# A change to a kernel

A Trainium2 kernel in Tile for eight cores. Each change is traced through the code before it is run; then its result is given, and at the end why.

## The reference

~~~python
import numpy as np
import jax
import jax.numpy as jnp
def _softmax(x, axis=-1):
    return jax.nn.softmax(x, axis=axis)
def _gelu(x):
    return jax.nn.gelu(x, approximate=True)
def _silu(x):
    return jax.nn.silu(x)
def _sigmoid(x):
    return jax.nn.sigmoid(x)
def _layernorm(x, axis=-1, eps=1e-05):
    m = jnp.mean(x, axis=axis, keepdims=True)
    v = jnp.var(x, axis=axis, keepdims=True)
    return (x - m) / jnp.sqrt(v + eps)
def _scatter_add(tgt, idx, src, axis=0):
    return tgt.at[idx].add(src)
def _segment_sum(src, seg, n):
    return jax.ops.segment_sum(src, seg, n)
kernel_name = 'mk_flamingo_gated_d1_seqx_r4_7d5304'
def setup_float32(seed: int=0):
    np.random.seed(seed)
    _w = jnp.asarray
    def _rec_inputs():
        import jax
        import jax.numpy as jnp
        _rk = jax.random.key(0)
        x = -0.0002928 + 1 * jax.random.normal(jax.random.fold_in(_rk, 1), (16, 128, 256), jnp.float32)
        _lenS = 128 - jax.random.randint(jax.random.fold_in(_rk, 7), (16,), 0, max(1, 128 // 4) + 1, jnp.int32)
        _lenS2 = 128 - jax.random.randint(jax.random.fold_in(_rk, 8), (16,), 0, max(1, 128 // 4) + 1, jnp.int32)
        _ctx_1024P = jax.random.normal(jax.random.fold_in(_rk, 11), (16, 16, 256), jnp.float32)
        _ctx_1024c = jax.random.dirichlet(jax.random.fold_in(_rk, 511), 0.3 * jnp.ones((16,), jnp.float32), (16, 128))
        _ctx_1024t = jnp.einsum('bsk,bkd->bsd', _ctx_1024c, _ctx_1024P)
        _ctx_1024t = _ctx_1024t * jax.lax.rsqrt(jnp.mean(jnp.square(_ctx_1024t)) + 1e-12) * 0.953939
        ctx_1024 = -1.39393e-06 + 0.999914 * (_ctx_1024t + 0.3 * jax.random.normal(jax.random.fold_in(_rk, 611), (16, 128, 256), jnp.float32))
        _g = jax.random.normal(jax.random.fold_in(_rk, 9001), (2, 1), jnp.float32)
        _g = jnp.sign(_g) * jnp.maximum(jnp.abs(_g), 1.0) + (_g == 0) * 1.0
        g_xattn = _g[0]
        g_ffn = _g[1]
        return (x, ctx_1024, g_xattn, g_ffn)
    x, ctx_1024, g_xattn, g_ffn = _rec_inputs()
    def _L0_xattn_setup():
        import jax, jax.numpy as jnp
        import numpy as np
        NUM_HEADS = 16
        key = jax.random.key(0)
        ks = jax.random.split(key, 8)
        B, S, E = (2, 512, 256)
        std = 0.02
        return {'q': jax.random.normal(ks[0], (B, S, E), dtype=jnp.float32), 'k': jax.random.normal(ks[1], (B, S, E), dtype=jnp.float32), 'v': jax.random.normal(ks[2], (B, S, E), dtype=jnp.float32), 'Wq': jax.random.normal(ks[3], (E, E), dtype=jnp.float32) * std, 'Wk': jax.random.normal(ks[4], (E, E), dtype=jnp.float32) * std, 'Wv': jax.random.normal(ks[5], (E, E), dtype=jnp.float32) * std, 'Wo': jax.random.normal(ks[6], (E, E), dtype=jnp.float32) * std, 'bo': jnp.zeros((E,), dtype=jnp.float32)}
    _L0_xattn_all = _L0_xattn_setup()
    _L0_xattn_in = {k: v for k, v in _L0_xattn_all.items() if k in ('Wq', 'Wk', 'Wv', 'Wo', 'bo')}
    del _L0_xattn_all
    def _L0_ffn_setup():
        import jax, jax.numpy as jnp
        import numpy as np
        DM = 256
        NEXPERTS = 32
        EXPERTSETS = 4
        EXPERTSIZE = 32
        BATCH, SEQ = (4, 512)
        key = jax.random.key(0)
        k0, k1, k2, k3 = jax.random.split(key, 4)
        scale = 0.02
        x = jax.random.normal(k0, (BATCH, SEQ, DM), jnp.float32)
        controller = jax.random.normal(k1, (DM, NEXPERTS, EXPERTSETS), jnp.float32) * scale
        f1 = jax.random.normal(k2, (DM, NEXPERTS, EXPERTSETS, EXPERTSIZE), jnp.float32) * scale
        bias = jnp.zeros((NEXPERTS, EXPERTSETS, EXPERTSIZE), jnp.float32)
        f2 = jax.random.normal(k3, (NEXPERTS, EXPERTSETS, EXPERTSIZE, DM), jnp.float32) * scale
        return {'x': x, 'controller': controller, 'f1': f1, 'bias': bias, 'f2': f2}
    _L0_ffn_all = _L0_ffn_setup()
    _L0_ffn_in = {k: v for k, v in _L0_ffn_all.items() if k in ('controller', 'f1', 'bias', 'f2')}
    del _L0_ffn_all
    return {'x': x, 'ctx_1024': ctx_1024, 'g_xattn': g_xattn, 'g_ffn': g_ffn, 'L0_xattn_Wq': _L0_xattn_in['Wq'], 'L0_xattn_Wk': _L0_xattn_in['Wk'], 'L0_xattn_Wv': _L0_xattn_in['Wv'], 'L0_xattn_Wo': _L0_xattn_in['Wo'], 'L0_xattn_bo': _L0_xattn_in['bo'], 'L0_ffn_controller': _L0_ffn_in['controller'], 'L0_ffn_f1': _L0_ffn_in['f1'], 'L0_ffn_bias': _L0_ffn_in['bias'], 'L0_ffn_f2': _L0_ffn_in['f2']}
def reference_float32(x, ctx_1024, g_xattn, g_ffn, L0_xattn_Wq, L0_xattn_Wk, L0_xattn_Wv, L0_xattn_Wo, L0_xattn_bo, L0_ffn_controller, L0_ffn_f1, L0_ffn_bias, L0_ffn_f2):
    import jax
    import jax.numpy as jnp
    def _L0_xattn_ref(q, k, v, Wq, Wk, Wv, Wo, bo):
        import jax, jax.numpy as jnp
        import numpy as np
        NUM_HEADS = 16
        B, S, E = q.shape
        H = NUM_HEADS
        D = E // H
        Q = (q @ Wq.T).reshape(B, S, H, D).transpose(0, 2, 1, 3)
        K = (k @ Wk.T).reshape(B, S, H, D).transpose(0, 2, 1, 3)
        V = (v @ Wv.T).reshape(B, S, H, D).transpose(0, 2, 1, 3)
        scores = jnp.einsum('bhsd,bhtd->bhst', Q, K)
        causal = jnp.tril(jnp.ones((S, S), dtype=bool))
        scores = jnp.where(causal, scores, -jnp.inf)
        scores = scores / np.sqrt(D).astype(np.float32)
        attn = jax.nn.softmax(scores, axis=-1)
        out = jnp.einsum('bhst,bhtd->bhsd', attn, V)
        out = out.transpose(0, 2, 1, 3).reshape(B, S, E)
        return out @ Wo.T + bo
    def _L0_ffn_ref(x, controller, f1, bias, f2):
        import jax, jax.numpy as jnp
        import numpy as np
        DM = 256
        NEXPERTS = 32
        EXPERTSETS = 4
        EXPERTSIZE = 32
        BATCH, SEQ = (4, 512)
        B, L, d = x.shape
        t = controller.shape[1]
        g = L // t
        grouped = x.reshape(B, g, t, d)
        logits = jnp.einsum('bgtd,des->bgtes', grouped, controller)
        tie = jnp.linspace(0.0, 1e-06, t, dtype=logits.dtype).reshape(t, 1, 1)
        logits = logits + tie
        perm = (logits == jnp.max(logits, axis=-3, keepdims=True)).astype(x.dtype)
        perm = jax.lax.stop_gradient(perm)
        dispatched = jnp.einsum('bgtd,bgtes->bgesd', grouped, perm)
        inner = jax.nn.relu(jnp.einsum('bgesd,desf->bgesf', dispatched, f1) + bias)
        intermediate = jnp.einsum('bgesf,esfd->bgesd', inner, f2)
        out = jnp.einsum('bgesd,bgtes->bgtd', intermediate, perm)
        return out.reshape(B, L, d)
    x = x + jnp.tanh(g_xattn[0]) * _L0_xattn_ref(_layernorm(x, axis=-1), ctx_1024, ctx_1024, L0_xattn_Wq, L0_xattn_Wk, L0_xattn_Wv, L0_xattn_Wo, L0_xattn_bo)
    x = x + jnp.tanh(g_ffn[0]) * _L0_ffn_ref(_layernorm(x, axis=-1), L0_ffn_controller, L0_ffn_f1, L0_ffn_bias, L0_ffn_f2)
    return x
_drawn_inputs = setup_float32
def setup_float32(seed=0):
    import zlib
    import numpy as np
    out = dict(_drawn_inputs(seed))
    spreads = {'L0_xattn_bo': (0.0, 0.1), 'L0_ffn_bias': (0.0, 0.553)}
    factors = {'L0_xattn_Wq': 8.0, 'L0_xattn_Wk': 8.0}
    for name, (base, spread) in spreads.items():
        noise = np.random.default_rng([zlib.crc32(name.encode()), seed]).standard_normal(out[name].shape)
        drawn = base * np.exp(spread * noise) if base else spread * noise
        out[name] = jnp.asarray(drawn.astype(out[name].dtype))
    for name, factor in factors.items():
        out[name] = (out[name] * factor).astype(out[name].dtype)
    return out
def setup_inputs():
    return {k: jnp.asarray(v).astype(jnp.bfloat16) for k, v in setup_float32(0).items()}
def reference(**inputs):
    out = reference_float32(**{k: v.astype(jnp.float32) for k, v in inputs.items()})
    return jax.tree.map(lambda v: v.astype(jnp.bfloat16), out)
~~~

## The kernel

This version passes the check below.

~~~python
from contextlib import ExitStack
import ml_dtypes
import numpy as np
from concourse import bass, mybir
from concourse.libnrt import get_dma_mask_from_physical, logical_to_physical_core_id
BF = mybir.dt.bfloat16
F32 = mybir.dt.float32
ALU = mybir.AluOpType
ACTF = mybir.ActivationFunctionType
AX = mybir.AxisListType
NEG = -1e30
def input_shard_spec():
    a = ("core_a", "core_b", "hbm")
    return {"x": (a, None, None), "ctx_1024": (a, None, None)}
def _consts():
    p = np.arange(128)
    q = np.arange(128)
    c2 = {}
    es_of = (p // 32) * 8 + (p % 32) % 8
    rep = np.zeros((128, 4, 128))
    for s in range(4):
        rep[s * 32 + es_of, s, p] = 1.0
    c2["rep"] = rep.reshape(128, 512)
    c2["gx"] = (((p % 32) // 8)[:, None] == (q // 32)[None, :]).astype(np.float32)
    t3 = np.zeros((128, 32), np.float32)
    rest = np.linspace(0.0, 1e-6, 32, dtype=np.float32)
    for k in range(3):
        part = rest.astype(ml_dtypes.bfloat16).astype(np.float32)
        t3[k] = part
        rest = rest - part
    c2["tie"] = t3
    return c2
def _pack(c):
    offs, o = {}, 0
    for k in c:
        offs[k] = (o, o + c[k].shape[1])
        o += c[k].shape[1]
    return np.concatenate(list(c.values()), axis=1).astype(np.float32).astype(ml_dtypes.bfloat16), offs, o
def kernel(tc, ins, outs):
    nc = tc.nc
    out = outs[0]
    c2 = _consts()
    a2, o2, n2 = _pack(c2)
    d2 = nc.inline_tensor(a2, name="cst2")
    with ExitStack() as es:
        sb = es.enter_context(tc.sbuf_pool(name="sb", bufs=1))
        wk = es.enter_context(tc.sbuf_pool(name="wk", bufs=2))
        ps = es.enter_context(tc.psum_pool(name="ps", bufs=2))
        es.enter_context(tc.manual_schedule())
        def pt(tag, shape, dt=F32):
            return ps.tile(shape, dt, name=f"p{tag}", tag=tag, bufs=2)
        x_sb = sb.tile([128, 2, 256], BF, name="x_sb")
        ctx_sb = sb.tile([128, 2, 256], BF, name="ctx_sb")
        wn = {k: sb.tile([128, 2, 256], BF, name=f"{k}_n") for k in ("Wq", "Wk")}
        wT = {k: sb.tile([128, 2, 256], BF, name=f"{k}_T") for k in ("Wv", "Wo")}
        cs2 = sb.tile([128, n2], BF, name="cs2")
        ctl = sb.tile([128, 2, 128], BF, name="ctl")
        bnp = sb.tile([128, 128], BF, name="bnp")
        g2 = sb.tile([128, 2], BF, name="g2")
        bop = sb.tile([128, 256], BF, name="bop")
        f1 = sb.tile([128, 2, 4096], BF, name="f1_sb")
        f2 = sb.tile([128, 32, 256], BF, name="f2_sb")
        dma = nc.sync.dma_start
        warm = sb.tile([128, 512], BF, name="warm")
        nc.vector.memset(warm[:], 0.0)
        nc.vector.memset(bnp[:], 0.0)
        nc.vector.memset(bop[:], 0.0)
        def wload(k):
            dma(out=wn[k][:], in_=ins[f"L0_xattn_{k}"][:, :].rearrange("(a p) d -> p a d", p=128))
        nc.scalar.preload_act_table_set("natural_log_exp_and_others")
        dma(out=x_sb[:, 0, :], in_=ins["x"][0, :, :])
        wload("Wk")
        dma(out=x_sb[:, 1, :], in_=ins["x"][1, :, :])
        dma(out=ctx_sb[:], in_=ins["ctx_1024"][:, :, :].rearrange("b t d -> t b d"))
        wload("Wq")
        for k in ("Wv", "Wo"):
            nc.sync.dma_start_transpose(out=wT[k][:], in_=ins[f"L0_xattn_{k}"][:, :])
        dma(out=g2[:, 0:1], in_=ins["g_xattn"][:].unsqueeze(0).to_broadcast([128, 1]))
        dma(out=g2[:, 1:2], in_=ins["g_ffn"][:].unsqueeze(0).to_broadcast([128, 1]))
        dma(out=bnp[0:32, :], in_=ins["L0_ffn_bias"][:, :, :].rearrange("e s f -> (e s f)").rearrange("(b p) -> b p", p=128))
        dma(out=bop[0:1, :], in_=ins["L0_xattn_bo"][:].unsqueeze(0))
        dma(out=cs2[:], in_=d2[:, :])
        dma(out=ctl[:], in_=ins["L0_ffn_controller"][:, :, :].rearrange("(a p) e s -> p a (e s)", p=128))
        f1r = ins["L0_ffn_f1"][:, :, :, :].rearrange("(a p) e s f -> p a (e s f)", p=128)
        f2r = ins["L0_ffn_f2"][:, :, :, :].rearrange("e s f d -> (e s f) d").rearrange("(b p) d -> p b d", p=128)
        for h in range(2):
            dma(out=f1[:, :, 2048 * h : 2048 * h + 2048], in_=f1r[:, :, 2048 * h : 2048 * h + 2048])
        for h in range(4):
            dma(out=f2[:, 8 * h : 8 * h + 8, :], in_=f2r[:, 8 * h : 8 * h + 8, :])
        def C(k):
            a, b = o2[k]
            return cs2[:, a:b]
        W4 = {}
        for k in ("Wk", "Wq"):
            W4[k] = sb.tile([128, 2, 16, 32], BF, name=f"{k}_4")
            nc.vector.memset(W4[k][:, :, :, 16:32], 0.0)
        epst = sb.tile([128, 1], F32, name="epst")
        nc.gpsimd.memset(epst[:], 1e-5)
        ones = sb.tile([128, 128], BF, name="ones")
        nc.gpsimd.memset(ones[:], 1.0)
        ident_t = sb.tile([128, 128], BF, name="ident")
        nc.gpsimd.affine_select(
            out=ident_t[:], in_=ones[:], pattern=[[-1, 128]], compare_op=ALU.is_equal, fill=0.0, base=0, channel_multiplier=1
        )
        ident = ident_t[:]
        mqk = sb.tile([128, 128], BF, name="mqk")
        nc.gpsimd.affine_select(
            out=mqk[:], in_=warm[:, 0:128], pattern=[[-1, 128]], compare_op=ALU.is_ge, fill=NEG, base=0, channel_multiplier=1
        )
        mkq = sb.tile([128, 128], BF, name="mkq")
        nc.gpsimd.affine_select(
            out=mkq[:], in_=warm[:, 0:128], pattern=[[1, 128]], compare_op=ALU.is_ge, fill=NEG, base=0, channel_multiplier=-1
        )
        nmx, ibd, pmX = [], [], []
        for n in ("nmx0", "nmx1"):
            t = sb.tile([128, 4, 128], BF, name=n)
            nc.gpsimd.memset(t[:], 0.0)
            nmx.append(t)
        vaug = sb.tile([128, 2, 16, 17], BF, name="vaug")
        nc.gpsimd.memset(vaug[:, :, :, 16:17], 1.0)
        every = [sb.tile([128, 8, 256], BF, name=f"every{b}") for b in range(2)]
        onesrow = sb.tile([128, 1], F32, name="onesrow")
        nc.vector.tensor_reduce(out=onesrow[:], in_=ident_t[:, 16::32], axis=AX.X, op=ALU.max)
        def ln_stats(src):
            st = wk.tile([128, 6], F32, name="st")
            nc.vector.bn_stats(out=st[:], in_=src)
            mv = wk.tile([128, 2], F32, name="mv")
            nc.vector.bn_aggr(out=mv[:], in_=st[:])
            return mv
        def ln_rstd(mv):
            ve = wk.tile([128, 1], F32, name="ve")
            nc.scalar.activation(out=ve[:], in_=mv[:, 1:2], func=ACTF.Ln, bias=epst[:])
            rs = wk.tile([128, 1], F32, name="rs")
            nc.scalar.activation(out=rs[:], in_=ve[:], func=ACTF.Exp, scale=-0.5)
            return mv, rs
        def ln_norm(src, dst, mv, rs):
            nc.vector.tensor_scalar(
                out=dst, in0=src, scalar1=mv[:, 0:1], scalar2=rs[:], op0=ALU.subtract, op1=ALU.mult
            )
        T = {}
        causal = {"S": mqk, "ST": mkq}
        def fill(tag, n, cols=512):
            w = pt(tag, [128, 512])
            for _ in range(n):
                nc.tensor.matmul(out=w[:, 0:cols], lhsT=warm[:, 0:128], rhs=warm[:, 0:cols], start=True, stop=True, skip_group_check=True)
        def masks(key, b, slots, tag):
            for i in slots:
                T[key, b, i] = pt(tag, [128, 4, 128])
                nc.tensor.matmul(
                    out=T[key, b, i][:],
                    lhsT=ident,
                    rhs=causal[key][:].unsqueeze(1).to_broadcast([128, 4, 128]),
                    start=True,
                    stop=False,
                    skip_group_check=True,
                )
        xln = sb.tile([128, 2, 256], BF, name="xln")
        kT = [sb.tile([128, 4, 128], BF, name=f"kT{b}") for b in range(2)]
        qT = [sb.tile([128, 4, 128], BF, name=f"qT{b}") for b in range(2)]
        xT = [sb.tile([128, 2, 128], BF, name=f"xT{b}") for b in range(2)]
        ctxT = [sb.tile([128, 2, 128], BF, name=f"ctxT{b}") for b in range(2)]
        copy = {"act": nc.scalar.copy, "dve": nc.vector.tensor_copy}
        def wtrans(k, tag):
            for ch in range(2):
                tp = pt(tag, [128, 256], BF)
                for et in range(2):
                    nc.tensor.transpose(
                        out=tp[:, et * 128 : et * 128 + 128], in_=wn[k][:, et, ch * 128 : ch * 128 + 128], identity=ident
                    )
                copy["dve" if ch else "act"](out=W4[k][:, ch, :, 0:16], in_=tp[:].rearrange("p (g r) -> p g r", r=16))
        def trans(dst, src, tag, eng):
            tp = pt(tag, [128, 2, 128], BF)
            for ch in range(2):
                nc.tensor.transpose(out=tp[:, ch, :], in_=src[:, ch * 128 : ch * 128 + 128], identity=ident)
            copy[eng](out=dst[:], in_=tp[:])
        def proj(k, src, vs, tag):
            p = pt(tag, [128, len(vs), 128])
            for n, v in enumerate(vs):
                for ch in range(2):
                    nc.tensor.matmul(
                        out=p[:, n, :],
                        lhsT=W4[k][:, ch, 4 * v : 4 * v + 4, :].rearrange("p g r -> p (g r)"),
                        rhs=src[:, ch, :],
                        start=ch == 0,
                        stop=ch == 1,
                        skip_group_check=True,
                    )
            return p
        def kproj(b, vs, tag, eng):
            p = proj("Wk", ctxT[b], vs, tag)
            o = kT[b][:, vs[0] : vs[-1] + 1, :]
            if eng == "act":
                nc.scalar.activation(out=o, in_=p[:], func=ACTF.Identity, bias=onesrow[:])
            else:
                nc.vector.tensor_scalar(out=o, in0=p[:], scalar1=onesrow[:], scalar2=None, op0=ALU.add)
        def qproj(b, vs, tag, eng):
            p = proj("Wq", xT[b], vs, tag)
            copy[eng](out=qT[b][:, vs[0] : vs[-1] + 1, :], in_=p[:])
        def vproj(b):
            p = pt("m", [128, 256])
            for ch in range(2):
                nc.tensor.matmul(out=p[:], lhsT=ctxT[b][:, ch, :], rhs=wT["Wv"][:, ch, :], start=ch == 0, stop=ch == 1)
            nc.scalar.copy(out=vaug[:, b, :, 0:16], in_=p[:].rearrange("p (h d) -> p h d", h=16))
        def scores(b, slots, vs=(0, 1, 2, 3)):
            for v in vs:
                for i in slots:
                    r = slice(32 * i, 32 * i + 17)
                    nc.tensor.matmul(
                        out=T["S", b, i][:, v, :], lhsT=qT[b][r, v, :], rhs=kT[b][r, v, :], start=False, stop=True, skip_group_check=True
                    )
        def rowmax(b, i):
            nc.vector.tensor_reduce(out=nmx[b][:, :, 32 * i + 16], in_=T["S", b, i][:], axis=AX.X, op=ALU.max, negate=True)
        qT2 = [sb.tile([128, 4, 128], BF, name=f"qTm{b}") for b in range(2)]
        def addmax0(b):
            T["am", b] = pt("m", [128, 4, 128])
            nc.tensor.matmul(out=T["am", b][:], lhsT=ident, rhs=qT[b][:], start=True, stop=False, skip_group_check=True)
        def addmax(b, eng):
            p = T["am", b]
            for v in range(4):
                nc.tensor.matmul(out=p[:, v, :], lhsT=nmx[b][:, v, :], rhs=ident, start=False, stop=True, skip_group_check=True)
            copy[eng](out=qT2[b][:], in_=p[:])
        def scoresT(b, slots, bare=None):
            for i in slots:
                if ("ST", b, i) not in T:
                    T["ST", b, i] = pt(bare, [128, 4, 128])
                    T["bare", b, i] = True
            for v in range(4):
                for i in slots:
                    r = slice(32 * i, 32 * i + 17)
                    nc.tensor.matmul(
                        out=T["ST", b, i][:, v, :], lhsT=kT[b][r, v, :], rhs=qT2[b][r, v, :], start=("bare", b, i) in T, stop=True, skip_group_check=True
                    )
        def expo(b, i):
            pT = wk.tile([128, 4, 128], BF, name="pT", bufs=8)
            nc.scalar.activation(out=pT[:], in_=T["ST", b, i][:], func=ACTF.Exp, scale=0.25)
            if ("bare", b, i) in T:
                pm = wk.tile([128, 4, 128], BF, name="pm", bufs=4)
                nc.gpsimd.affine_select(
                    out=pm[:], in_=pT[:], pattern=[[0, 4], [1, 128]], compare_op=ALU.is_ge, fill=0.0, base=0, channel_multiplier=-1
                )
                pT = pm
            T["p", b, i] = pT
        def pv(b, slots):
            if ("po", b) not in T:
                T["po", b] = pt("m", [128, 16, 17])
            for i in slots:
                for v in range(4):
                    h = 4 * v + i
                    nc.tensor.matmul(
                        out=T["po", b][:, h, :], lhsT=T["p", b, i][:, v, :], rhs=vaug[:, b, h, :], start=True, stop=True, skip_group_check=True
                    )
        def o_norm(b):
            po = T["po", b]
            rec = wk.tile([128, 16], F32, name="rec")
            nc.vector.reciprocal(out=rec[:], in_=po[:, :, 16])
            on = wk.tile([128, 16, 16], BF, name="on")
            nc.vector.tensor_tensor(
                out=on[:], in0=po[:, :, 0:16], in1=rec[:].unsqueeze(2).to_broadcast([128, 16, 16]), op=ALU.mult
            )
            T["on", b] = on[:].rearrange("p h d -> p (h d)")
        def o_trans(b, eng):
            tp = pt("C", [128, 2, 128], BF)
            for ch in range(2):
                nc.tensor.transpose(out=tp[:, ch, :], in_=T["on", b][:, ch * 128 : ch * 128 + 128], identity=ident)
            oT = wk.tile([128, 2, 128], BF, name="oT")
            copy[eng](out=oT[:], in_=tp[:])
            T["oT", b] = oT
        def o_bias(b):
            p = pt("C", [128, 256])
            nc.tensor.matmul(out=p[:], lhsT=ones[:], rhs=bop[:], start=True, stop=False, skip_group_check=True)
            T["wo", b] = p
        def o_proj(b):
            for ch in range(2):
                nc.tensor.matmul(
                    out=T["wo", b][:], lhsT=T["oT", b][:, ch, :], rhs=wT["Wo"][:, ch, :], start=False, stop=ch == 1, skip_group_check=True
                )
        def f_x1(b):
            x1 = wk.tile([128, 256], F32, name="x1")
            nc.vector.scalar_tensor_tensor(
                out=x1[:], in0=T["wo", b][:], scalar=tg[:, 0:1], in1=x_sb[:, b, :], op0=ALU.mult, op1=ALU.add
            )
            T["x1", b] = x1
        ob = sb.tile([128, 2, 256], BF, name="ob")
        dT = sb.tile([128, 2, 2, 2, 4, 64], BF, name="dT")
        def f_stats(b):
            T["mv", b] = ln_stats(T["x1", b][:])
        def f_rstd(b):
            T["mv", b] = ln_rstd(T["mv", b])
        def f_norm(b):
            xl = wk.tile([128, 256], BF, name="xl")
            ln_norm(T["x1", b][:], xl[:], *T["mv", b])
            T["xl", b] = xl
        def f_xlT(b):
            tp = pt("A", [128, 2, 128], BF)
            for ch in range(2):
                nc.tensor.transpose(out=tp[:, ch, :], in_=T["xl", b][:, ch * 128 : ch * 128 + 128], identity=ident)
            xlT = wk.tile([128, 2, 128], BF, name="xlT")
            nc.scalar.copy(out=xlT[:], in_=tp[:])
            T["xlT", b] = xlT
        def f_tie(b):
            pl = pt("m", [128, 4, 32])
            nc.tensor.matmul(
                out=pl[:], lhsT=ones[:], rhs=C("tie").unsqueeze(1).to_broadcast([128, 4, 32]), start=True, stop=False, skip_group_check=True
            )
            T["pl", b] = pl
        def f_logits(b):
            for ch in range(2):
                nc.tensor.matmul(
                    out=T["pl", b][:], lhsT=ctl[:, ch, :], rhs=T["xlT", b][:, ch, :], start=False, stop=ch == 1, skip_group_check=True
                )
        def f_mx(b):
            T["mx", b] = wk.tile([128, 4], F32, name="mx")
            nc.vector.tensor_reduce(out=T["mx", b][:], in_=T["pl", b][:], axis=AX.X, op=ALU.max)
        def f_eq(b):
            pl, mx = T["pl", b], T["mx", b]
            pm = pmX[b][:].rearrange("p g t -> p (g t)")
            diag = bass.AP(tensor=pm.tensor, offset=pm.offset, ap=[list(pm.ap[0]), [160, 4], [1, 32]])
            nc.vector.tensor_tensor(out=diag, in0=pl[:], in1=mx[:].unsqueeze(2).to_broadcast([128, 4, 32]), op=ALU.is_equal)
            T["diag", b] = diag
        def f_perm(b):
            pbd = wk.tile([128, 4, 128], BF, name="pbd")
            tp = pt("A", [128, 4, 128], BF)
            for g in range(4):
                nc.tensor.transpose(out=tp[:, g, :], in_=pmX[b][:, g, :], identity=ident)
            nc.vector.tensor_copy(out=pbd[:], in_=tp[:])
            T["pbd", b] = pbd
        def f_dispatch(b, hf):
            for ch in range(2):
                T["pd", hf, ch] = pt("AB"[ch], [128, 4, 64])
                nc.tensor.matmul(
                    out=T["pd", hf, ch][:],
                    lhsT=T["xl", b][:, ch * 128 : ch * 128 + 128],
                    rhs=T["pbd", b][:, :, hf * 64 : hf * 64 + 64],
                    start=True,
                    stop=True,
                    skip_group_check=True,
                )
        def f_dT(b, hf):
            for ch in range(2):
                copy["act" if ch == 0 else "dve"](out=dT[:, hf, ch, b, :, :], in_=T["pd", hf, ch][:])
        def f_rep(b):
            px = pt("m", [128, 4, 128])
            rep = C("rep").rearrange("p (s r) -> p s r", s=4)
            for s in range(4):
                nc.tensor.matmul(out=px[:, s, :], lhsT=rep[:, s, :], rhs=T["diag", b], start=True, stop=True, skip_group_check=True)
            T["px", b] = px
        def f_pX(b):
            pc = wk.tile([128, 4, 128], BF, name="pc")
            nc.scalar.copy(out=pc[:], in_=T["px", b][:])
            pX = wk.tile([128, 4, 128], BF, name="pX")
            nc.gpsimd.tensor_tensor(out=pX[:], in0=pc[:], in1=C("gx").unsqueeze(1).to_broadcast([128, 4, 128]), op=ALU.mult)
            T["pX", b] = pX
        def f_bias():
            for hf in range(2):
                T["pi", hf] = pt("C", [128, 2, 16, 16])
                nc.tensor.matmul(
                    out=T["pi", hf][:],
                    lhsT=bnp[:],
                    rhs=BMc[:, 16 * hf : 16 * hf + 16, :].unsqueeze(1).to_broadcast([128, 2, 16, 16]),
                    start=True,
                    stop=False,
                    skip_group_check=True,
                )
        def f_inner(b, hf, kks):
            for kk in kks:
                k = 16 * hf + kk
                for ch in range(2):
                    nc.tensor.matmul(
                        out=T["pi", hf][:, b, kk, :].rearrange("p (g e) -> p g e", g=4),
                        lhsT=f1[:, ch, k * 128 : k * 128 + 128],
                        rhs=dT[:, hf, ch, b, :, kk * 4 : kk * 4 + 4],
                        start=False,
                        stop=ch == 1,
                        skip_group_check=True,
                    )
        def f_relu(b, hf):
            t = ibd[b][:, 8 * hf : 8 * hf + 8, :, :]
            piv = T["pi", hf][:, b, :, :].rearrange("p (a two) (g e) -> p a two g e", two=2, g=4)
            for par in range(2):
                o = t[:, :, par, :].rearrange("p a (g e) -> p a g e", g=4)[:, :, :, 4 * par : 4 * par + 4]
                nc.scalar.activation(out=o, in_=piv[:, :, par, :, :], func=ACTF.Relu)
        def f_second(b, sets):
            t = ibd[b]
            if ("it", b) not in T:
                T["it", b] = wk.tile([128, 4, 256], BF, name="it")
            it = T["it", b]
            for s in sets:
                p2 = pt("AB"[s % 2], [128, 256])
                for par in range(2):
                    for j in range(4):
                        a = s * 4 + j
                        nc.tensor.matmul(
                            out=p2[32 * j : 32 * j + 32, :],
                            lhsT=t[:, a, par, :],
                            rhs=f2[:, 2 * a + par, :],
                            start=par == 0,
                            stop=par == 1,
                            skip_group_check=True,
                            tile_position=(0, 32 * j),
                        )
                copy["dve" if s % 2 == 0 else "act"](out=it[:, s, :], in_=p2[:])
        def f_comb(b, sets, first=False, last=False):
            if first:
                T["pf", b] = pt("m", [128, 256])
            for s in sets:
                nc.tensor.matmul(
                    out=T["pf", b][:],
                    lhsT=T["pX", b][:, s, :],
                    rhs=T["it", b][:, s, :],
                    start=first and s == sets[0],
                    stop=last and s == sets[-1],
                    skip_group_check=True,
                )
        def f_out(b):
            nc.vector.scalar_tensor_tensor(
                out=ob[:, b, :], in0=T["pf", b][:], scalar=tg[:, 1:2], in1=T["x1", b][:], op0=ALU.mult, op1=ALU.add
            )
        outv = out[:, :, :].rearrange("(r b) t d -> b t r d", b=2)
        def send(b, n):
            for arm in tc.SwitchCoreId([mybir.EngineType.Pool, mybir.EngineType.SP], n=512):
                rank = arm.logical % 8
                parity = arm.node_id_4 & 1
                first = arm.logical - rank
                phys = [logical_to_physical_core_id(first + r, parity, trn_type="TRN2") for r in range(8)]
                assert phys[rank] == int(arm) % 128 and {p // 8 for p in phys} == {phys[0] // 8}
                masks_to_0 = [get_dma_mask_from_physical(p, phys[0]) for p in phys]
                if rank == 0:
                    nc.sync.dma_start(out=outv[b][:, 0, :], in_=ob[:, b, :])
                    if b == 0:
                        cc.wait_entry_barrier(synchronizes=[every[0][:], every[1][:]])
                    cc.wait_inc(cc.sems[b], sum(bin(m).count("1") for m in masks_to_0[1:]), acquire=[every[b][:]])
                    cuts = [1 + 7 * k // n for k in range(n + 1)]
                    for r in (slice(*c) for c in zip(cuts, cuts[1:])):
                        nc.sync.dma_start(out=outv[b][:, r, :], in_=every[b][:, r, :])
                else:
                    cc.remote_dma(
                        every[b][:, rank, :],
                        ob[:, b, :],
                        remote_sem=cc.sems[b],
                        pid=phys[0] % 8,
                        routing_id=arm.pa.rid,
                        dma_engine_mask=masks_to_0[rank],
                    )
        al, lo, hi = (0, 1, 2, 3), (0, 1), (2, 3)
        fill("m", 1)
        masks("S", 0, lo, "A")
        masks("S", 0, hi, "B")
        mv0 = ln_rstd(ln_stats(x_sb[:, 0, :]))
        mv1 = ln_stats(x_sb[:, 1, :])
        ln_norm(x_sb[:, 0, :], xln[:, 0, :], *mv0)
        for b in range(2):
            t = sb.tile([128, 4, 128], BF, name=f"pmX{b}")
            nc.gpsimd.memset(t[:], 0.0)
            pmX.append(t)
        for b in range(2):
            t = sb.tile([128, 16, 2, 32], BF, name=f"ibd{b}")
            nc.gpsimd.memset(t[:], 0.0)
            ibd.append(t)
        BMc = sb.tile([128, 32, 16], BF, name="BMc")
        ones4 = ones[:].unsqueeze(2).to_broadcast([128, 128, 16])
        nc.gpsimd.affine_select(
            out=BMc[:], in_=ones4[:, 0:32, :], pattern=[[1, 32], [0, 16]], compare_op=ALU.is_equal, fill=0.0, base=0, channel_multiplier=-1
        )
        zero4 = warm[:].rearrange("p (k g e) -> p k g e", k=32, g=4)
        nc.gpsimd.affine_select(
            out=BMc[32:36, :, :].rearrange("p k (g e) -> p k g e", g=4),
            in_=zero4[32:36],
            pattern=[[0, 32], [0, 4], [1, 4]],
            compare_op=ALU.is_equal,
            fill=NEG,
            base=0,
            channel_multiplier=-1,
        )
        nc.gpsimd.affine_select(
            out=bnp[32:36, :].rearrange("p (e f) -> p e f", e=4),
            in_=ones[32:36, :].rearrange("p (e f) -> p e f", e=4),
            pattern=[[1, 4], [0, 32]],
            compare_op=ALU.is_equal,
            fill=0.0,
            base=0,
            channel_multiplier=-1,
        )
        wtrans("Wk", "C")
        mv1 = ln_rstd(mv1)
        trans(ctxT[0], ctx_sb[:, 0, :], "m", "dve")
        trans(xT[0], xln[:, 0, :], "m", "dve")
        wtrans("Wq", "C")
        ln_norm(x_sb[:, 1, :], xln[:, 1, :], *mv1)
        kproj(0, lo, "m", "act")
        kproj(0, hi, "m", "dve")
        qproj(0, lo, "C", "act")
        qproj(0, hi, "C", "dve")
        trans(ctxT[1], ctx_sb[:, 1, :], "m", "act")
        trans(xT[1], xln[:, 1, :], "m", "act")
        scores(0, al, lo)
        scores(0, al, hi)
        for i in range(4):
            rowmax(0, i)
        kproj(1, al, "m", "act")
        qproj(1, al, "m", "act")
        masks("S", 1, lo, "C")
        masks("S", 1, hi, "A")
        tg = sb.tile([128, 2], F32, name="tg")
        eg = sb.tile([128, 2], F32, name="eg")
        nc.scalar.activation(out=eg[:], in_=g2[:], func=ACTF.Exp, scale=2.0)
        rg = sb.tile([128, 2], F32, name="rg")
        e1 = sb.tile([128, 2], F32, name="e1")
        nc.gpsimd.tensor_scalar(out=e1[:], in0=eg[:], scalar1=1.0, scalar2=None, op0=ALU.add)
        vproj(0)
        scores(1, al)
        addmax0(0)
        addmax(0, "act")
        vproj(1)
        for i in range(4):
            rowmax(1, i)
        masks("ST", 0, (2,), "C")
        scoresT(0, lo, "B")
        masks("ST", 0, (3,), "C")
        scoresT(0, hi)
        addmax0(1)
        for i in range(4):
            expo(0, i)
        addmax(1, "dve")
        masks("ST", 1, hi, "A")
        nc.vector.reciprocal(out=rg[:], in_=e1[:])
        nc.gpsimd.tensor_scalar(out=tg[:], in0=rg[:], scalar1=-2.0, scalar2=1.0, op0=ALU.mult, op1=ALU.add)
        fill("B", 1, 256)
        pv(0, lo)
        pv(0, hi)
        o_norm(0)
        scoresT(1, lo, "B")
        scoresT(1, hi)
        for i in range(4):
            expo(1, i)
        o_bias(0)
        fill("C", 2, 256)
        o_trans(0, "dve")
        fill("m", 2, 256)
        o_proj(0)
        f_x1(0)
        cc = es.enter_context(tc.collective(replica_groups=[list(range(8))], shared_outs=[e[:] for e in every], sems=2))
        fill("C", 2, 256)
        pv(1, hi)
        pv(1, lo)
        f_tie(0)
        f_stats(0)
        f_rstd(0)
        o_norm(1)
        f_norm(0)
        o_bias(1)
        fill("B", 4, 256)
        o_trans(1, "act")
        f_xlT(0)
        o_proj(1)
        f_logits(0)
        f_x1(1)
        f_mx(0)
        f_eq(0)
        f_tie(1)
        fill("B", 2, 256)
        f_bias()
        f_stats(1)
        f_perm(0)
        f_rstd(1)
        f_rep(0)
        f_norm(1)
        f_dispatch(0, 0)
        f_dispatch(0, 1)
        f_dT(0, 0)
        f_dT(0, 1)
        f_xlT(1)
        f_inner(0, 0, range(16))
        f_pX(0)
        f_relu(0, 0)
        f_logits(1)
        f_mx(1)
        f_eq(1)
        f_inner(0, 1, range(16))
        f_relu(0, 1)
        f_perm(1)
        f_second(0, lo)
        f_second(0, hi)
        f_dispatch(1, 0)
        f_dT(1, 0)
        f_dispatch(1, 1)
        f_dT(1, 1)
        f_rep(1)
        f_comb(0, al, first=True, last=True)
        f_out(0)
        send(0, 4)
        f_pX(1)
        f_inner(1, 0, range(16))
        f_relu(1, 0)
        f_inner(1, 1, range(16))
        f_relu(1, 1)
        f_second(1, al)
        f_comb(1, al, first=True, last=True)
        f_out(1)
        send(1, 1)
~~~

## The check

Each version is built for the chip and then run in the instruction-level simulator with its race detector on. The run must end, and the outputs must be finite and agree with the reference within bounds. A version can fail by a data race, a semaphore race, a deadlock, NaN or inf, wrong values, a read of memory that it has not written, or a refusal by the build. The simulator fills memory that was never written with NaN and refuses most reads of bytes that still belong to an earlier tile. Tile gives a tile its slot at its first write; tiles of one tag take their slots in the order in which the code first writes them, while other ready work may be reordered; a deadlock over slots is found when the kernel is built.

## Change 1, to the kernel above

~~~diff
--- before.py
+++ after.py
@@ -47,8 +47,11 @@
         wk = es.enter_context(tc.sbuf_pool(name="wk", bufs=2))
         ps = es.enter_context(tc.psum_pool(name="ps", bufs=2))
         es.enter_context(tc.manual_schedule())
+        banks = {k: [f"{k}0", f"{k}1"] for k in "ABCm"}
         def pt(tag, shape, dt=F32):
-            return ps.tile(shape, dt, name=f"p{tag}", tag=tag, bufs=2)
+            t = banks[tag].pop(0)
+            banks[tag].append(t)
+            return ps.tile(shape, dt, name=f"p{t}", tag=t, bufs=1)
         x_sb = sb.tile([128, 2, 256], BF, name="x_sb")
         ctx_sb = sb.tile([128, 2, 256], BF, name="ctx_sb")
         wn = {k: sb.tile([128, 2, 256], BF, name=f"{k}_n") for k in ("Wq", "Wk")}
@@ -83,10 +86,10 @@
         dma(out=ctl[:], in_=ins["L0_ffn_controller"][:, :, :].rearrange("(a p) e s -> p a (e s)", p=128))
         f1r = ins["L0_ffn_f1"][:, :, :, :].rearrange("(a p) e s f -> p a (e s f)", p=128)
         f2r = ins["L0_ffn_f2"][:, :, :, :].rearrange("e s f d -> (e s f) d").rearrange("(b p) d -> p b d", p=128)
-        for h in range(2):
-            dma(out=f1[:, :, 2048 * h : 2048 * h + 2048], in_=f1r[:, :, 2048 * h : 2048 * h + 2048])
         for h in range(4):
-            dma(out=f2[:, 8 * h : 8 * h + 8, :], in_=f2r[:, 8 * h : 8 * h + 8, :])
+            dma(out=f1[:, :, 1024 * h : 1024 * h + 1024], in_=f1r[:, :, 1024 * h : 1024 * h + 1024])
+        for a, z in ((0, 8), (8, 14), (14, 20), (20, 26), (26, 32)):
+            dma(out=f2[:, a:z, :], in_=f2r[:, a:z, :])
         def C(k):
             a, b = o2[k]
             return cs2[:, a:b]
@@ -160,6 +163,11 @@
         xT = [sb.tile([128, 2, 128], BF, name=f"xT{b}") for b in range(2)]
         ctxT = [sb.tile([128, 2, 128], BF, name=f"ctxT{b}") for b in range(2)]
         copy = {"act": nc.scalar.copy, "dve": nc.vector.tensor_copy}
+        def scaled(eng, o, i, g):
+            if eng == "act":
+                nc.scalar.activation(out=o, in_=i, func=ACTF.Identity, scale=g)
+            else:
+                nc.vector.tensor_scalar(out=o, in0=i, scalar1=g, scalar2=None, op0=ALU.mult)
         def wtrans(k, tag):
             for ch in range(2):
                 tp = pt(tag, [128, 256], BF)
@@ -263,32 +271,29 @@
             for ch in range(2):
                 nc.tensor.transpose(out=tp[:, ch, :], in_=T["on", b][:, ch * 128 : ch * 128 + 128], identity=ident)
             oT = wk.tile([128, 2, 128], BF, name="oT")
-            copy[eng](out=oT[:], in_=tp[:])
+            scaled(eng, oT[:], tp[:], tg[:, 0:1])
             T["oT", b] = oT
         def o_bias(b):
-            p = pt("C", [128, 256])
-            nc.tensor.matmul(out=p[:], lhsT=ones[:], rhs=bop[:], start=True, stop=False, skip_group_check=True)
-            T["wo", b] = p
+            if b == 0:
+                t = banks["m"].pop(0)
+                T["X"] = ps.tile([128, 2, 256], F32, name="pX", tag=t, bufs=1)
+            T["x1", b] = T["X"][:, b, :]
+            nc.tensor.matmul(out=T["x1", b], lhsT=ident, rhs=x_sb[:, b, :], start=True, stop=False, skip_group_check=True)
+            nc.tensor.matmul(out=T["x1", b], lhsT=ones[:], rhs=bop2[:], start=False, stop=False, skip_group_check=True)
         def o_proj(b):
             for ch in range(2):
                 nc.tensor.matmul(
-                    out=T["wo", b][:], lhsT=T["oT", b][:, ch, :], rhs=wT["Wo"][:, ch, :], start=False, stop=ch == 1, skip_group_check=True
+                    out=T["x1", b], lhsT=T["oT", b][:, ch, :], rhs=wT["Wo"][:, ch, :], start=False, stop=ch == 1, skip_group_check=True
                 )
-        def f_x1(b):
-            x1 = wk.tile([128, 256], F32, name="x1")
-            nc.vector.scalar_tensor_tensor(
-                out=x1[:], in0=T["wo", b][:], scalar=tg[:, 0:1], in1=x_sb[:, b, :], op0=ALU.mult, op1=ALU.add
-            )
-            T["x1", b] = x1
         ob = sb.tile([128, 2, 256], BF, name="ob")
         dT = sb.tile([128, 2, 2, 2, 4, 64], BF, name="dT")
         def f_stats(b):
-            T["mv", b] = ln_stats(T["x1", b][:])
+            T["mv", b] = ln_stats(T["x1", b])
         def f_rstd(b):
             T["mv", b] = ln_rstd(T["mv", b])
         def f_norm(b):
             xl = wk.tile([128, 256], BF, name="xl")
-            ln_norm(T["x1", b][:], xl[:], *T["mv", b])
+            ln_norm(T["x1", b], xl[:], *T["mv", b])
             T["xl", b] = xl
         def f_xlT(b):
             tp = pt("A", [128, 2, 128], BF)
@@ -326,9 +331,10 @@
             T["pbd", b] = pbd
         def f_dispatch(b, hf):
             for ch in range(2):
-                T["pd", hf, ch] = pt("AB"[ch], [128, 4, 64])
+                if hf == 0:
+                    T["pd", ch] = pt("AB"[ch], [128, 2, 4, 64])
                 nc.tensor.matmul(
-                    out=T["pd", hf, ch][:],
+                    out=T["pd", ch][:, hf, :, :],
                     lhsT=T["xl", b][:, ch * 128 : ch * 128 + 128],
                     rhs=T["pbd", b][:, :, hf * 64 : hf * 64 + 64],
                     start=True,
@@ -337,9 +343,9 @@
                 )
         def f_dT(b, hf):
             for ch in range(2):
-                copy["act" if ch == 0 else "dve"](out=dT[:, hf, ch, b, :, :], in_=T["pd", hf, ch][:])
+                copy["act" if ch == 0 else "dve"](out=dT[:, hf, ch, b, :, :], in_=T["pd", ch][:, hf, :, :])
         def f_rep(b):
-            px = pt("m", [128, 4, 128])
+            px = pt("B", [128, 4, 128])
             rep = C("rep").rearrange("p (s r) -> p s r", s=4)
             for s in range(4):
                 nc.tensor.matmul(out=px[:, s, :], lhsT=rep[:, s, :], rhs=T["diag", b], start=True, stop=True, skip_group_check=True)
@@ -398,23 +404,20 @@
                             skip_group_check=True,
                             tile_position=(0, 32 * j),
                         )
-                copy["dve" if s % 2 == 0 else "act"](out=it[:, s, :], in_=p2[:])
-        def f_comb(b, sets, first=False, last=False):
-            if first:
-                T["pf", b] = pt("m", [128, 256])
+                scaled("dve" if s % 2 == 0 else "act", it[:, s, :], p2[:], tg[:, 1:2])
+        def f_comb(b, sets, last=False):
             for s in sets:
                 nc.tensor.matmul(
-                    out=T["pf", b][:],
+                    out=T["x1", b],
                     lhsT=T["pX", b][:, s, :],
                     rhs=T["it", b][:, s, :],
-                    start=first and s == sets[0],
+                    start=False,
                     stop=last and s == sets[-1],
                     skip_group_check=True,
                 )
         def f_out(b):
-            nc.vector.scalar_tensor_tensor(
-                out=ob[:, b, :], in0=T["pf", b][:], scalar=tg[:, 1:2], in1=T["x1", b][:], op0=ALU.mult, op1=ALU.add
-            )
+            nc.vector.tensor_copy(out=ob[:, b, 0:128], in_=T["x1", b][:, 0:128])
+            nc.scalar.copy(out=ob[:, b, 128:256], in_=T["x1", b][:, 128:256])
         outv = out[:, :, :].rearrange("(r b) t d -> b t r d", b=2)
         def send(b, n):
             for arm in tc.SwitchCoreId([mybir.EngineType.Pool, mybir.EngineType.SP], n=512):
@@ -505,7 +508,13 @@
         nc.scalar.activation(out=eg[:], in_=g2[:], func=ACTF.Exp, scale=2.0)
         rg = sb.tile([128, 2], F32, name="rg")
         e1 = sb.tile([128, 2], F32, name="e1")
-        nc.gpsimd.tensor_scalar(out=e1[:], in0=eg[:], scalar1=1.0, scalar2=None, op0=ALU.add)
+        one1 = sb.tile([128, 1], F32, name="one1")
+        nc.gpsimd.memset(one1[:], 1.0)
+        nc.scalar.activation(out=e1[:], in_=eg[:], func=ACTF.Ln, bias=one1[:])
+        nc.scalar.activation(out=rg[:], in_=e1[:], func=ACTF.Exp, scale=-1.0)
+        nc.gpsimd.tensor_scalar(out=tg[:], in0=rg[:], scalar1=-2.0, scalar2=1.0, op0=ALU.mult, op1=ALU.add)
+        bop2 = sb.tile([128, 256], BF, name="bop2")
+        nc.gpsimd.tensor_scalar(out=bop2[:], in0=bop[:], scalar1=tg[:, 0:1], scalar2=None, op0=ALU.mult)
         vproj(0)
         scores(1, al)
         addmax0(0)
@@ -522,8 +531,6 @@
             expo(0, i)
         addmax(1, "dve")
         masks("ST", 1, hi, "A")
-        nc.vector.reciprocal(out=rg[:], in_=e1[:])
-        nc.gpsimd.tensor_scalar(out=tg[:], in0=rg[:], scalar1=-2.0, scalar2=1.0, op0=ALU.mult, op1=ALU.add)
         fill("B", 1, 256)
         pv(0, lo)
         pv(0, hi)
@@ -533,30 +540,26 @@
         for i in range(4):
             expo(1, i)
         o_bias(0)
+        o_bias(1)
+        o_trans(0, "dve")
         fill("C", 2, 256)
-        o_trans(0, "dve")
-        fill("m", 2, 256)
         o_proj(0)
-        f_x1(0)
         cc = es.enter_context(tc.collective(replica_groups=[list(range(8))], shared_outs=[e[:] for e in every], sems=2))
         fill("C", 2, 256)
         pv(1, hi)
         pv(1, lo)
-        f_tie(0)
         f_stats(0)
         f_rstd(0)
         o_norm(1)
         f_norm(0)
-        o_bias(1)
+        f_tie(0)
         fill("B", 4, 256)
         o_trans(1, "act")
         f_xlT(0)
         o_proj(1)
         f_logits(0)
-        f_x1(1)
         f_mx(0)
         f_eq(0)
-        f_tie(1)
         fill("B", 2, 256)
         f_bias()
         f_stats(1)
@@ -569,6 +572,7 @@
         f_dT(0, 0)
         f_dT(0, 1)
         f_xlT(1)
+        f_tie(1)
         f_inner(0, 0, range(16))
         f_pX(0)
         f_relu(0, 0)
@@ -585,7 +589,7 @@
         f_dispatch(1, 1)
         f_dT(1, 1)
         f_rep(1)
-        f_comb(0, al, first=True, last=True)
+        f_comb(0, al, last=True)
         f_out(0)
         send(0, 4)
         f_pX(1)
@@ -594,6 +598,6 @@
         f_inner(1, 1, range(16))
         f_relu(1, 1)
         f_second(1, al)
-        f_comb(1, al, first=True, last=True)
+        f_comb(1, al, last=True)
         f_out(1)
         send(1, 1)
~~~

### Trace

1. The diff in order, without judgement.
- `pt`: tags become `A0,A1,B0,B1,C0,C1,m0,m1` with `bufs=1`, handed out in rotation.
- The `f1` load becomes four pieces and the `f2` load five.
- `scaled` is new: a copy with a per-partition factor, on ACT or DVE.
- `o_trans` multiplies by `tg[:, 0:1]`.
- `o_bias` takes one `m` tag out of rotation for `T["X"]` [128, 2, 256] F32. It writes x by identity, then `bop2`; `o_proj` adds to it. `f_x1` is gone.
- `f_stats` and `f_norm` read PSUM.
- `f_dispatch` and `f_dT` use one [128, 2, 4, 64] tile per ch.
- `f_rep` moves to B.
- `f_second` scales by `tg[:, 1:2]`, `f_comb` adds into `T["x1", b]`, and `f_out` copies in two halves.
- The gate uses Ln and Exp; `one1` and `bop2` are new.
- `o_bias(1)` moves directly behind `o_bias(0)`, `f_tie` moves later, and `fill("m", 2, 256)` goes.

2. Space: eight tags with one slot each, every tile at most 2048 bytes (512 × 4), give eight banks. `T["X"]` is 2 × 256 × 4 = 2048 bytes and shares tag `m0` or `m1`, so no ninth bank is needed.

3. Does any m tile wait for a slot that a later access still holds? In order: fill m0, ctxT0 m1, xT0 m0, kproj m1 then m0, ctxT1 m1, xT1 m0, kproj(1) m1, qproj(1) m0, vproj(0) m1, addmax0(0) m0, vproj(1) m1, addmax0(1) m0, pv(0) m1. `o_bias(0)` pops m0, whose last reader is the copy in `addmax(1, "dve")`, issued earlier. From there only m1 remains: pv(1) after `o_norm(0)`, `f_tie(0)` after `o_norm(1)`, `f_tie(1)` after `f_eq(0)`. The moves of `f_tie` fit the single slot.

4. The same question for C. wtrans takes C0,C1 twice, qproj(0) C0,C1, the S masks of batch 1 C0,C1, and the ST masks C0 and C1 after `rowmax(1, 0)` and `rowmax(1, 1)`. `o_trans(0)` takes C0 after `expo(0,2)`, the fill C1, the second fill C0, `o_trans(1)` C1, and `f_bias` C0 then C1, kept to the end. Every holder is read before its successor.

5. A: S masks A0,A1; S masks of batch 1; ST masks A0,A1; `f_xlT(0)` A0, `f_perm(0)` A1, dispatch(0) A0, `f_xlT(1)` A1, `f_perm(1)` A0, second(0) A1,A0, dispatch(1) A1, second(1) A0,A1. B: S masks B0,B1, bare ST B0,B1, fill B0, bare ST of batch 1 B1,B0, fill B1, fill B0, `f_rep(0)` B1, dispatch(0) B0, second(0) B1,B0, dispatch(1) B1, `f_rep(1)` B0, second(1) B1,B0. `f_pX(0)` reads B1 before second(0), and `f_pX(1)` reads B0 before second(1). No slot cycle appears.

6. Merged dispatch tile: `f_dispatch(1, 1)` writes columns 256 to 511 of a bank whose columns 0 to 255 `f_dT(1, 0)` reads. Tile orders two engines on one bank of one tile. `start=True` of hf 1 clears the bits of hf 0, but hf 0 is a single finished matmul and its data stay. Nothing is lost there.

7. Loads: `f1` slices 0–1023 through 3072–4095 cover 4096 columns; the `f2` cuts 0, 8, 14, 20, 26, 32 leave no gap.

8. Gate: tanh(g) = 1 − 2/(e^{2g}+1). `e1` is ln(eg + 1), `rg` is exp(−e1) = 1/(eg + 1), and `tg` is −2·rg + 1. `one1` is memset before the Ln. `tg` and `bop2` are written before `o_bias(0)`, the first reader; `bop` is zeroed, then row 0 loaded. The GpSimd operands are in SBUF. In `o_trans` and `f_second` the factor is a [128, 1] F32 column, legal on ACT and DVE.

9. Algebra: x + tg0·(o·Wo + bo), then tg1·intermediate combined by pX, matches the reference if the sums in X survive. `bn_stats`, `ln_norm` and `f_out` each have one PSUM tensor input on DVE, and reads amid accumulation are ordered by Tile's bank tracking.

10. Do the sums in X survive? `T["X"][:, 0, :]` is bytes 0 to 1023 and `T["X"][:, 1, :]` is bytes 1024 to 2047 of one bank, all four quadrants. Both calls run
`lhsT=ident, rhs=x_sb[:, b, :], start=True, stop=False`.
The Trainium skill (PSUM) states that a first-matmul flag clears the written bits, not the data, over the whole 2 KiB bank in each quadrant written, whichever columns the matmul names.

11. By hand. `o_bias(0)` ident: all bits clear, then columns 0–255 hold x0 with bits set. `o_bias(0)` ones: `start=False`, the bits are set, and the columns hold x0 + tg0·bo. `o_bias(1)` ident with `start=True`: bits of columns 0–511 clear, then 256–511 set to x1. `o_bias(1)` ones adds there. Columns 0–255 still hold x0 + tg0·bo, with clear bits.

12. Next on X is `o_proj(0)`. ch=0 is `start=False`, lands on columns 0–255 with clear bits, and overwrites: x0 + tg0·bo is gone. ch=1 finds the bits set and adds. `T["x1", 0]` is therefore only the gated projection. Does TensorE order save it? The skill states that matmuls complete in program order, and the code puts `o_bias(1)` before `o_proj(0)`, so every schedule loses the sum. `skip_group_check=True` is set on these matmuls.

13. Batch 1 keeps its sums: no later `start=True` touches X, as `f_comb` uses `start=False`. For batch 0, `f_stats(0)` and `f_norm(0)` work on the wrong rows, and `f_out(0)` writes an output without x, which has unit spread. The values stay finite: the variance has 1e-5 added before Ln.

14. Forecast: slots, ordering, operands and loads close. The second start flag in X's bank is met on every schedule and should give finite wrong values in the first batch of each core.

Verdict before the run: it gives wrong values (chance of passing: 5 in 100).

### Result

The version gave wrong values.

~~~text
AssertionError: relative error 7.072198e-01 > 2e-2
assert 0.7072198332370854 < 0.02
~~~

## Trying a fix

Steps 10 to 12 found it: the relative error 7.072198e-01 against 2e-2 fits batch 0's lost x. One repair is to start X's bank only once. One 512-column identity matmul also makes every later X matmul overlap that start.

~~~diff
--- before.py
+++ after.py
@@ -278,6 +278,6 @@
                 t = banks["m"].pop(0)
                 T["X"] = ps.tile([128, 2, 256], F32, name="pX", tag=t, bufs=1)
+                nc.tensor.matmul(out=T["X"][:], lhsT=ident, rhs=x_sb[:], start=True, stop=False, skip_group_check=True)
             T["x1", b] = T["X"][:, b, :]
-            nc.tensor.matmul(out=T["x1", b], lhsT=ident, rhs=x_sb[:, b, :], start=True, stop=False, skip_group_check=True)
             nc.tensor.matmul(out=T["x1", b], lhsT=ones[:], rhs=bop2[:], start=False, stop=False, skip_group_check=True)
         def o_proj(b):
~~~

The single start writes both halves of X and sets all 512 columns' bits; bias, projection and combine matmuls all use start=False, so each adds. The output is exactly 2048 bytes, one bank, and x_sb is complete long before. Tags and slots stay as traced. The remaining risk is a second fault hidden by the wrong values, such as rounding of the gated bf16 operands or an ordering of reads in the shared bank; both look small. Chance of passing: 91 in 100.

The patched version passed the check.

The run confirms that one start over X's 512 columns restores the sums; the patched version was not run on a chip. It cures the fault and adds no wait beyond what the adds need, except that batch 0's start now also reads `x_sb[:, 1, :]`, which the layer norm of batch 1 has read long before. Keeping both identity matmuls with `start=b == 0` is another place to mend, not run here.

## Why change 1 failed

The deciding rule is in the Trainium skill (PSUM): a first matmul clears the written bits, not the data, over the whole 2 KiB bank in the quadrants it writes. Before the change each batch had its own `pt("C", [128, 256])` tile in a bank of its own, and `f_x1` added x on the Vector engine. On a chip. The same loss would be met: the skill page gives the clearing as measured on trn2, with wrong numbers and no error.

The trace in hindsight. The forecast of wrong values was right, and steps 10 to 12 decided it. Step 8 has one slip: the first reader of `tg` is the GpSimd product that makes `bop2`, not `o_bias(0)`, which reads only `bop2`. The code writes `tg` before that product, so nothing turns on it.

The slot orders of steps 3 to 5 hold on a recount. The failing run reached the output comparison and the patched version passed, so no deadlock over slots was hidden behind the wrong values. The pass also bears out step 13: with `start=False` in `f_comb`, the sums in X survive to `f_out`.

To carry over. When separate accumulators are merged into one PSUM bank, list every `start=True` and every PE transpose of 1- or 2-byte elements on that bank in issue order, with the 32-partition quadrants it writes. Check that none falls between the first matmul and the last `start=False` matmul of another group that shares one of those quadrants.
